# Row-sum path rebuilt on stacked weights with a two-column sum, q placement moved to one engine, prologue reordered

A Trainium2 kernel in raw Bass, reviewed for correctness before it was run.

## The reference

~~~python
import numpy as np
import jax
import jax.numpy as jnp
def _softmax(x, axis=-1):
    return jax.nn.softmax(x, axis=axis)
def _gelu(x):
    return jax.nn.gelu(x, approximate=True)
def _silu(x):
    return jax.nn.silu(x)
def _sigmoid(x):
    return jax.nn.sigmoid(x)
def _layernorm(x, axis=-1, eps=1e-05):
    m = jnp.mean(x, axis=axis, keepdims=True)
    v = jnp.var(x, axis=axis, keepdims=True)
    return (x - m) / jnp.sqrt(v + eps)
def _scatter_add(tgt, idx, src, axis=0):
    return tgt.at[idx].add(src)
def _segment_sum(src, seg, n):
    return jax.ops.segment_sum(src, seg, n)
kernel_name = 'mk_adaln_ffn_d1_seqx_r4_6cd185'
def setup_inputs(seed: int=0):
    np.random.seed(seed)
    _w = jnp.asarray
    def _rec_inputs():
        import jax
        import jax.numpy as jnp
        _rk = jax.random.key(seed)
        x = -7.109e-05 + 0.9999 * jax.random.normal(jax.random.fold_in(_rk, 1), (64, 64, 1024), jnp.float32)
        _lenS = 64 - jax.random.randint(jax.random.fold_in(_rk, 7), (64,), 0, max(1, 64 // 4) + 1, jnp.int32)
        _lenS2 = 64 - jax.random.randint(jax.random.fold_in(_rk, 8), (64,), 0, max(1, 64 // 4) + 1, jnp.int32)
        itok_B_0_15 = jax.random.randint(jax.random.fold_in(_rk, 11), (64,), 0, 16, jnp.int32)
        return (x, itok_B_0_15)
    x, itok_B_0_15 = _rec_inputs()
    def _L0_cond_setup():
        import jax, jax.numpy as jnp
        import numpy as np
        NUM_CONDITIONS = 16
        IN_CH = 64
        OUT_CH = 64
        B = 64
        T = 1024
        key = jax.random.key(seed)
        k_x, k_w, k_c = jax.random.split(key, 3)
        x = jax.random.normal(k_x, (B, IN_CH, T), dtype=jnp.float32)
        bound = float(np.sqrt(6.0 / IN_CH))
        weights = jax.random.uniform(k_w, (NUM_CONDITIONS, IN_CH, OUT_CH), dtype=jnp.float32, minval=-bound, maxval=bound)
        condition = jax.random.randint(k_c, (B,), 0, NUM_CONDITIONS, dtype=jnp.int64)
        return {'x': x, 'weights': weights, 'condition': condition}
    _L0_cond_all = _L0_cond_setup()
    _L0_cond_in = {k: v for k, v in _L0_cond_all.items() if k in ('weights',)}
    del _L0_cond_all
    def _L0_ffn_setup():
        import jax, jax.numpy as jnp
        import numpy as np
        IN_FEATURES = 1024
        def _dequantize(qweight, scale, zero_point):
            N, K_packed = qweight.shape
            groups = K_packed // 3
            p = qweight.reshape(N, groups, 3)
            v0 = p[:, :, 0] & 63
            v1 = p[:, :, 0] >> 6 & 63
            v2 = p[:, :, 1] & 63
            v3 = p[:, :, 2] & 63
            unpacked = jnp.stack([v0, v1, v2, v3], axis=2).reshape(N, groups * 4)
            unpacked = unpacked[:, :IN_FEATURES]
            return (unpacked.astype(jnp.float32) - zero_point) * scale
        key = jax.random.key(seed)
        k1, k2, k3, k4, k5 = jax.random.split(key, 5)
        x = jax.random.normal(k1, (8, 512, 1024), dtype=jnp.float32)
        qweight = jax.random.randint(k2, (1024, 768), 0, 1024, dtype=jnp.int32)
        weight_scale = jax.random.uniform(k3, (1024, 1), dtype=jnp.float32) * 0.02 + 0.001
        weight_zero_point = jax.random.uniform(k4, (1024, 1), dtype=jnp.float32) * 63.0
        bias = jax.random.normal(k5, (1024,), dtype=jnp.float32)
        return {'x': x, 'qweight': qweight, 'weight_scale': weight_scale, 'weight_zero_point': weight_zero_point, 'bias': bias}
    _L0_ffn_all = _L0_ffn_setup()
    _L0_ffn_in = {k: v for k, v in _L0_ffn_all.items() if k in ('qweight', 'weight_scale', 'weight_zero_point', 'bias')}
    del _L0_ffn_all
    return {'x': x, 'itok_B_0_15': itok_B_0_15, 'L0_cond_weights': _L0_cond_in['weights'], 'L0_ffn_qweight': _L0_ffn_in['qweight'], 'L0_ffn_weight_scale': _L0_ffn_in['weight_scale'], 'L0_ffn_weight_zero_point': _L0_ffn_in['weight_zero_point'], 'L0_ffn_bias': _L0_ffn_in['bias']}
def reference(x, itok_B_0_15, L0_cond_weights, L0_ffn_qweight, L0_ffn_weight_scale, L0_ffn_weight_zero_point, L0_ffn_bias):
    import jax
    import jax.numpy as jnp
    def _L0_cond_ref(x, weights, condition):
        import jax, jax.numpy as jnp
        import numpy as np
        NUM_CONDITIONS = 16
        IN_CH = 64
        OUT_CH = 64
        B = 64
        T = 1024
        W = weights[condition]
        return jnp.einsum('bct,bcd->bdt', x, W)
    def _L0_ffn_ref(x, qweight, weight_scale, weight_zero_point, bias):
        import jax, jax.numpy as jnp
        import numpy as np
        IN_FEATURES = 1024
        def _dequantize(qweight, scale, zero_point):
            N, K_packed = qweight.shape
            groups = K_packed // 3
            p = qweight.reshape(N, groups, 3)
            v0 = p[:, :, 0] & 63
            v1 = p[:, :, 0] >> 6 & 63
            v2 = p[:, :, 1] & 63
            v3 = p[:, :, 2] & 63
            unpacked = jnp.stack([v0, v1, v2, v3], axis=2).reshape(N, groups * 4)
            unpacked = unpacked[:, :IN_FEATURES]
            return (unpacked.astype(jnp.float32) - zero_point) * scale
        w = _dequantize(qweight, weight_scale, weight_zero_point)
        return jnp.einsum('bsk,nk->bsn', x, w) + bias
    x = x + _L0_ffn_ref(_L0_cond_ref(x, L0_cond_weights, itok_B_0_15), L0_ffn_qweight, L0_ffn_weight_scale, L0_ffn_weight_zero_point, L0_ffn_bias)
    return x
_drawn_inputs = setup_inputs
def setup_inputs(seed=0):
    import zlib
    import numpy as np
    out = dict(_drawn_inputs(seed))
    spreads = {}
    factors = {}
    for name, (base, spread) in spreads.items():
        noise = np.random.default_rng([zlib.crc32(name.encode()), seed]).standard_normal(out[name].shape)
        drawn = base * np.exp(spread * noise) if base else spread * noise
        out[name] = jnp.asarray(drawn.astype(out[name].dtype))
    for name, factor in factors.items():
        out[name] = (out[name] * factor).astype(out[name].dtype)
    return out
~~~

## The kernel before

This version passed the check below.

~~~python
from contextlib import ExitStack
import concourse.bass as bass
from concourse import mybir
ALU = mybir.AluOpType
ACT = mybir.ActivationFunctionType
F32 = mybir.dt.float32
F32R = mybir.dt.float32r
BF16 = mybir.dt.bfloat16
I32 = mybir.dt.int32
I16 = mybir.dt.int16
P = 128
WARMUP = 20
QCENTER = 32.0
QMASK = 63
QBITS = 6
def adaln_ffn(nc: bass.Bass, x, cond, weights, qweight, scale, zero, bias, out):
    B, C, K = x.shape
    NCOND, _, S = weights.shape
    N, KP = qweight.shape
    assert C == S == P // 2 and N == K
    G = KP // 3
    KT = K // P
    NT = N // P
    H = 2
    NH = N // H
    TILES = B // 2
    RING = 4
    LEAD = 3
    LOADLEAD = LEAD + RING
    TRIPS = TILES // RING
    assert TILES % RING == 0
    x_rows = x.rearrange("b c k -> (b c) k")
    out_rows = out.rearrange("b s n -> (b s) n")
    with ExitStack() as ctx:
        def sb(name, shape, dt):
            return ctx.enter_context(nc.sbuf_tensor(name, shape, dt))
        def psum(name, shape, dt):
            return ctx.enter_context(nc.psum_tensor(name, shape, dt))
        def sem(name):
            return ctx.enter_context(nc.semaphore(name))
        ids = sb("ids", [1, B], I32)
        x_sb = sb("x_sb", [P, RING, K], F32)
        w_sb = sb("w_sb", [P, RING, P], F32)
        y_hi = sb("y_hi", [P, RING, KT, P], F32R)
        y_lo = sb("y_lo", [P, RING, KT, P], F32R)
        qT = sb("qT", [P, KT, N], F32R)
        q_raw = sb("q_raw", [P, NT, KP], I32)
        q_int = sb("q_int", [P, 2, G, 4], I16)
        q_bf = sb("q_bf", [P, 4, K], BF16)
        ident = sb("ident", [P, P], BF16)
        scale_bc = sb("scale_bc", [P, N], F32)
        bias_bc = sb("bias_bc", [P, N], F32)
        zs_bc = sb("zs_bc", [P, N], F32)
        xsum = sb("xsum", [P, RING], F32)
        ysum = sb("ysum", [P, RING], F32)
        warm = sb("warm", [P, 512], BF16)
        junk = sb("junk", [P, K], BF16)
        resid = sb("resid", [P, RING, N], F32)
        o_sb = sb("o_sb", [P, 2, N], F32)
        y_ps = psum("y_ps", [P, 2, KT, P], F32)
        o_ps = psum("o_ps", [P, H, NH], F32)
        ysum_ps = psum("ysum_ps", [P, 512], F32)
        qt_ps = psum("qt_ps", [P, KT, P], BF16)
        qt_banks = [qt_ps[:, :, :], o_ps[:, 1, :].bitcast(BF16).rearrange("p (t n) -> p t n", t=KT)]
        ids_loaded = sem("ids_loaded")
        x_loaded = [sem(f"x_loaded{s}") for s in range(RING)]
        w_loaded = [sem(f"w_loaded{s}") for s in range(RING)]
        q_loaded = [sem(f"q_loaded{n}") for n in range(NT)]
        scale_loaded = sem("scale_loaded")
        zero_loaded = sem("zero_loaded")
        bias_loaded = sem("bias_loaded")
        w_zeroed = sem("w_zeroed")
        blank_ready = sem("blank_ready")
        ident_ready = sem("ident_ready")
        zs_part = sem("zs_part")
        q_part = sem("q_part")
        q_cast = sem("q_cast")
        qt_ps_ready = sem("qt_ps_ready")
        qt_ready = [sem(f"qt_ready{e}") for e in range(2)]
        warm_ready = sem("warm_ready")
        y_ps_ready = sem("y_ps_ready")
        y_hi_ready = sem("y_hi_ready")
        y_lo_ready = sem("y_lo_ready")
        xsum_ready = sem("xsum_ready")
        ysum_ps_ready = sem("ysum_ps_ready")
        ysum_ready = sem("ysum_ready")
        xbias_ready = sem("xbias_ready")
        resid_ready = sem("resid_ready")
        o_ps_ready = [sem(f"o_ps_ready{h}") for h in range(H)]
        scaled = [sem(f"scaled{h}") for h in range(H)]
        o_ready = [sem(f"o_ready{h}") for h in range(H)]
        o_stored = [[sem(f"o_stored{h}_{s}") for s in range(2)] for h in range(H)]
        block = ctx.enter_context(nc.Block())
        def x_arrived(eng, j, i):
            eng.wait_ge(x_loaded[j % RING], (i + j // RING + 1) * 16)
        @block.sync
        def _(sp):
            def load_x(j, i):
                t = i * RING + j
                sp.dma_start(x_sb[:, j % RING, :],
                             x_rows[bass.ds(t * P, P), :]).then_inc(x_loaded[j % RING], 16)
            def load_w(j, i):
                t = i * RING + j
                picked = [sp.value_load(ids[0:1, bass.ds(t * 2 + half, 1)], min_val=0, max_val=NCOND - 1)
                          for half in range(2)]
                for half in range(2):
                    rows = slice(half * S, (half + 1) * S)
                    sp.dma_start(w_sb[rows, j % RING, rows],
                                 weights[bass.ds(picked[half], 1), :, :].rearrange("a c s -> (a c) s")
                                 ).then_inc(w_loaded[j % RING], 16)
            def reload(j, i):
                old = i * RING + j - RING + 1
                sp.wait_ge(y_ps_ready, old * 2)
                sp.wait_ge(ysum_ps_ready, old)
                sp.wait_ge(xsum_ready, old)
                sp.wait_ge(xbias_ready, old)
                load_x(j, i)
                load_w(j, i)
            def store(j, i, h):
                t = i * RING + j
                sp.wait_ge(o_ready[h], t + 1)
                sp.dma_start(out_rows[bass.ds(t * P, P), h * NH:(h + 1) * NH],
                             o_sb[:, j % 2, h * NH:(h + 1) * NH]).then_inc(o_stored[h][j % 2], 16)
            def load_q(n):
                sp.dma_start(q_raw[:, n, :], qweight[n * P:(n + 1) * P, :]).then_inc(q_loaded[n], 16)
            def load_row(dst, src, s):
                sp.dma_start(dst[:], src.partition_broadcast(P)).then_inc(s, 16)
            sp.dma_start(ids[:], cond.rearrange("(a b) -> a b", a=1)).then_inc(ids_loaded, 16)
            load_x(0, 0)
            load_q(0)
            load_q(1)
            sp.wait_ge(ids_loaded, 16)
            sp.wait_ge(w_zeroed, 1)
            load_w(0, 0)
            load_x(1, 0)
            load_q(2)
            load_w(1, 0)
            load_q(3)
            load_row(scale_bc, scale.rearrange("n a -> (n a)"), scale_loaded)
            load_x(2, 0)
            load_q(4)
            load_w(2, 0)
            for n in range(5, NT):
                load_q(n)
            load_row(zs_bc, zero.rearrange("n a -> (n a)"), zero_loaded)
            load_row(bias_bc, bias, bias_loaded)
            load_x(3, 0)
            load_w(3, 0)
            for j in range(3):
                reload(j + RING, 0)
                store(j, 0, 0)
            for j in range(3):
                store(j, 0, 1)
                reload(j + LOADLEAD, 0)
            def step(j, i, loads=True):
                if loads:
                    reload(j + LOADLEAD, i)
                for h in range(H):
                    store(j, i, h)
            step(3, 0)
            with sp.Fori(1, TRIPS - 2) as i:
                for j in range(RING):
                    step(j, i)
            for t in range(TILES - 2 * RING, TILES):
                step(t % RING, t // RING, loads=t + LOADLEAD < TILES)
            for h in range(H):
                for s in range(2):
                    sp.wait_ge(o_stored[h][s], 16 * TILES // 2)
        @block.tensor
        def _(pe):
            def mix(j, i):
                t = i * RING + j
                slot = j % RING
                x_arrived(pe, j, i)
                pe.wait_ge(w_loaded[slot], (i + j // RING + 1) * 32)
                if not isinstance(t, int) or t >= 2:
                    pe.wait_ge(y_lo_ready, (t - 1) * 2)
                pe.wait_ge(xsum_ready, t + 1)
                if not isinstance(t, int) or t >= 1:
                    pe.wait_ge(ysum_ready, t)
                for kt in range(KT):
                    last = nc.tensor.matmul(y_ps[:, j % 2, kt, :], x_sb[:, slot, kt * P:(kt + 1) * P],
                                            w_sb[:, slot, :], start=True, stop=True)
                    if kt % (KT // 2) == KT // 2 - 1:
                        last.then_inc(y_ps_ready, 1)
                nc.tensor.matmul(ysum_ps[:, slot:slot + 1], w_sb[:, slot, :], xsum[:, slot:slot + 1],
                                 start=True, stop=True).then_inc(ysum_ps_ready, 1)
            def transpose_q(n):
                pe.wait_ge(q_cast, n + 1)
                if n >= 2:
                    pe.wait_ge(qt_ready[n % 2], n // 2)
                for kt in range(KT):
                    last = nc.tensor.transpose(qt_banks[n % 2][:, kt, :], q_bf[:, n % 4, kt * P:(kt + 1) * P],
                                               ident[:])
                last.then_inc(qt_ps_ready, 1)
            def linear(j, i, h):
                t = i * RING + j
                if h == 0:
                    pe.wait_ge(y_lo_ready, t * 2 + 2)
                if not isinstance(t, int) or t >= 1:
                    pe.wait_ge(scaled[h], t)
                for kt in range(KT):
                    for part in (y_hi, y_lo):
                        last = nc.tensor.matmul(o_ps[:, h, :], part[:, j % RING, kt, :],
                                                qT[:, kt, h * NH:(h + 1) * NH],
                                                start=(kt == 0 and part is y_hi),
                                                stop=(kt == KT - 1 and part is y_lo))
                last.then_inc(o_ps_ready[h], 1)
            def step(j, i, mixes=True):
                if mixes:
                    mix(j + LEAD, i)
                for h in range(H):
                    linear(j, i, h)
            pe.wait_ge(warm_ready, 1)
            for _ in range(WARMUP):
                nc.tensor.matmul(ysum_ps[:], warm[:, 0:P], warm[:], start=True, stop=True)
            mix(0, 0)
            pe.wait_ge(ident_ready, 1)
            transpose_q(0)
            transpose_q(1)
            mix(1, 0)
            transpose_q(2)
            transpose_q(3)
            for e in range(2):
                pe.wait_ge(qt_ready[e], NT // 4)
            linear(0, 0, 0)
            mix(2, 0)
            transpose_q(4)
            transpose_q(5)
            linear(1, 0, 0)
            transpose_q(6)
            transpose_q(7)
            linear(2, 0, 0)
            mix(3, 0)
            for e in range(2):
                pe.wait_ge(qt_ready[e], NT // 2)
            for j in range(3):
                linear(j, 0, 1)
                mix(j + RING, 0)
            for h in range(H):
                linear(3, 0, h)
            with pe.Fori(1, TRIPS - 1) as i:
                for j in range(RING):
                    step(j, i)
            for j in range(RING):
                step(j, TRIPS - 1, mixes=j + LEAD < RING)
        @block.scalar
        def _(act):
            def sum_x(j, i):
                x_arrived(act, j, i)
                if not isinstance(i, int) or i * RING + j >= RING:
                    act.wait_ge(ysum_ps_ready, i * RING + j - RING + 1)
                nc.scalar.activation(junk[:], x_sb[:, j % RING, :], ACT.Copy,
                                     accum_out=xsum[:, j % RING:j % RING + 1]).then_inc(xsum_ready, 1)
            def high(j, i):
                t = i * RING + j
                for half in range(2):
                    act.wait_ge(y_ps_ready, t * 2 + half + 1)
                    chunks = slice(half * KT // 2, (half + 1) * KT // 2)
                    nc.scalar.activation(y_hi[:, j % RING, chunks, :], y_ps[:, j % 2, chunks, :],
                                         ACT.Copy).then_inc(y_hi_ready, 1)
                act.wait_ge(ysum_ps_ready, t + 1)
                if not isinstance(t, int) or t >= RING:
                    act.wait_ge(resid_ready, t - RING + 1)
                nc.scalar.activation(ysum[:, j % RING:j % RING + 1], ysum_ps[:, j % RING:j % RING + 1],
                                     ACT.Copy).then_inc(ysum_ready, 1)
            def place_q(n):
                act.wait_ge(qt_ps_ready, n + 1)
                nc.scalar.activation(qT[:, :, n * P:(n + 1) * P], qt_banks[0], ACT.Copy).then_inc(qt_ready[0], 1)
            sum_x(0, 0)
            high(0, 0)
            place_q(0)
            sum_x(1, 0)
            place_q(2)
            high(1, 0)
            sum_x(2, 0)
            high(2, 0)
            place_q(4)
            place_q(6)
            sum_x(3, 0)
            high(3, 0)
            sum_x(4, 0)
            def step(j, i, highs=True, sums=True):
                if highs:
                    high(j + LEAD, i)
                if sums:
                    sum_x(j + LEAD + 1, i)
            for j in range(1, RING):
                step(j, 0)
            with act.Fori(1, TRIPS - 1) as i:
                for j in range(RING):
                    step(j, i)
            step(0, TRIPS - 1, sums=False)
        @block.vector
        def _(dve):
            def unpack_q(n):
                dve.wait_ge(q_loaded[n], 16)
                words = q_raw[:, n, :].bitcast(I16).rearrange("p (g w e) -> p g w e", w=3, e=2)
                to = q_int[:, n % 2, :, :]
                if n >= 2:
                    dve.wait_ge(q_cast, n - 1)
                nc.vector.tensor_scalar(to[:, :, 0], words[:, :, 0, 0], QMASK, None,
                                        ALU.bitwise_and).then_inc(q_part, 1)
                nc.vector.tensor_scalar(to[:, :, 1], words[:, :, 0, 0], QBITS, QMASK,
                                        ALU.logical_shift_right, ALU.bitwise_and).then_inc(q_part, 1)
                nc.vector.tensor_scalar(to[:, :, 2:4], words[:, :, 1:3, 0], QMASK, None,
                                        ALU.bitwise_and).then_inc(q_part, 1)
                dve.wait_ge(q_part, 3 * (n + 1))
                if n >= 4:
                    dve.wait_ge(qt_ps_ready, n - 3)
                nc.vector.tensor_scalar(q_bf[:, n % 4, :], to.rearrange("p g j -> p (g j)"), QCENTER, None,
                                        ALU.subtract).then_inc(q_cast, 1)
            def low(j, i):
                t = i * RING + j
                for half in range(2):
                    dve.wait_ge(y_hi_ready, t * 2 + half + 1)
                    chunks = slice(half * KT // 2, (half + 1) * KT // 2)
                    nc.vector.tensor_tensor(y_lo[:, j % RING, chunks, :], y_ps[:, j % 2, chunks, :],
                                            y_hi[:, j % RING, chunks, :].bitcast(F32),
                                            ALU.subtract).then_inc(y_lo_ready, 1)
            def residual(j, i):
                t = i * RING + j
                dve.wait_ge(xbias_ready, t + 1)
                dve.wait_ge(ysum_ready, t + 1)
                nc.vector.scalar_tensor_tensor(resid[:, j % RING, :], zs_bc[:], ysum[:, j % RING:j % RING + 1],
                                               resid[:, j % RING, :], ALU.mult, ALU.add).then_inc(resid_ready, 1)
            def scale_out(j, i, h):
                t = i * RING + j
                cols = slice(h * NH, (h + 1) * NH)
                dve.wait_ge(o_ps_ready[h], t + 1)
                if not isinstance(i, int):
                    dve.wait_ge(o_stored[h][j % 2], (i * (RING // 2) + j // 2) * 16)
                elif t >= 2:
                    dve.wait_ge(o_stored[h][j % 2], t // 2 * 16)
                nc.vector.tensor_tensor(o_sb[:, j % 2, cols], o_ps[:, h, :], scale_bc[:, cols],
                                        ALU.mult).then_inc(scaled[h], 1)
            def add_residual(j, i, h):
                t = i * RING + j
                cols = slice(h * NH, (h + 1) * NH)
                dve.wait_ge(scaled[h], t + 1)
                dve.wait_ge(resid_ready, t + 1)
                nc.vector.tensor_tensor(o_sb[:, j % 2, cols], o_sb[:, j % 2, cols],
                                        resid[:, j % RING, cols], ALU.add).then_inc(o_ready[h], 1)
            def finish(j, i, h):
                scale_out(j, i, h)
                add_residual(j, i, h)
            def place_q(n):
                dve.wait_ge(qt_ps_ready, n + 1)
                nc.vector.tensor_copy(qT[:, :, n * P:(n + 1) * P], qt_banks[1]).then_inc(qt_ready[1], 1)
            nc.vector.memset(warm[:], 0.0).then_inc(warm_ready, 1)
            unpack_q(0)
            unpack_q(1)
            low(0, 0)
            place_q(1)
            unpack_q(2)
            unpack_q(3)
            place_q(3)
            low(1, 0)
            unpack_q(4)
            dve.wait_ge(scale_loaded, 16)
            scale_out(0, 0, 0)
            unpack_q(5)
            unpack_q(6)
            low(2, 0)
            place_q(5)
            unpack_q(7)
            scale_out(1, 0, 0)
            dve.wait_ge(zero_loaded, 16)
            nc.vector.tensor_scalar(zs_bc[:], zs_bc[:], -1.0, QCENTER, ALU.mult, ALU.add).then_inc(zs_part, 1)
            dve.wait_ge(zs_part, 1)
            nc.vector.tensor_tensor(zs_bc[:], zs_bc[:], scale_bc[:], ALU.mult).then_inc(zs_part, 1)
            place_q(7)
            dve.wait_ge(zs_part, 2)
            for j in range(3):
                residual(j, 0)
                if j == 2:
                    scale_out(j, 0, 0)
                add_residual(j, 0, 0)
            low(3, 0)
            for j in range(3):
                finish(j, 0, 1)
                low(j + RING, 0)
            residual(3, 0)
            for h in range(H):
                finish(3, 0, h)
            def step(j, i, lows=True):
                if lows:
                    low(j + LEAD, i)
                residual(j, i)
                for h in range(H):
                    finish(j, i, h)
            with dve.Fori(1, TRIPS - 1) as i:
                for j in range(RING):
                    step(j, i)
            for j in range(RING):
                step(j, TRIPS - 1, lows=j + LEAD < RING)
        @block.gpsimd
        def _(pool):
            nc.gpsimd.memset(w_sb[:], 0.0).then_inc(w_zeroed, 1)
            nc.gpsimd.memset(ident[:], 0.0).then_inc(blank_ready, 1)
            pool.wait_ge(blank_ready, 1)
            nc.gpsimd.affine_select(out=ident[:], in_=ident[:], compare_op=ALU.not_equal, fill=1.0, base=0,
                                    pattern=[[-1, P]], channel_multiplier=1).then_inc(ident_ready, 1)
            pool.wait_ge(bias_loaded, 16)
            def add_bias(j, i):
                x_arrived(pool, j, i)
                if not isinstance(i, int) or i * RING + j >= RING:
                    for h in range(H):
                        pool.wait_ge(o_ready[h], i * RING + j - RING + 1)
                nc.gpsimd.tensor_tensor(resid[:, j % RING, :], x_sb[:, j % RING, :], bias_bc[:],
                                        ALU.add).then_inc(xbias_ready, 1)
            for j in range(RING):
                add_bias(j, 0)
            with pool.Fori(1, TRIPS) as i:
                for j in range(RING):
                    add_bias(j, i)
_INS = ['x', 'itok_B_0_15', 'L0_cond_weights', 'L0_ffn_qweight', 'L0_ffn_weight_scale',
        'L0_ffn_weight_zero_point', 'L0_ffn_bias']
def kernel(**inputs):
    import numpy as _np
    import concourse.bacc as _bacc
    from concourse import mybir as _mybir
    from concourse.bass_utils import run_bass_kernel_spmd as _run
    nc = _bacc.Bacc("TRN2", target_bir_lowering=False, num_devices=1)
    arrays, args = {}, []
    for name in _INS:
        a = _np.ascontiguousarray(inputs[name])
        arrays[f"in_{name}_dram"] = a
        args.append(nc.dram_tensor(f"in_{name}_dram", a.shape, _mybir.dt.from_np(a.dtype), kind="ExternalInput").ap())
    args.append(nc.dram_tensor("out_0_dram", inputs["x"].shape, _mybir.dt.float32, kind="ExternalOutput").ap())
    adaln_ffn(nc, *args)
    r = _run(nc, [arrays], core_ids=[0])
    return r.results[0]["out_0_dram"]
~~~

## The change

The correction sum `ysum` no longer goes through the block-diagonal `w_sb`. The two conditions' weights are also loaded stacked into `w_stack`, the row sums sit in a two-column `xsum` with zeros off the block, and one 64-row matmul gives both halves, which ScalarE copies to their partitions. Separating `sum_y` from `mix` lets the main mixing matmuls start without waiting for the row sums. All `place_q` copies move to ScalarE under a single `qt_ready`, which frees VectorE during the prologue for unpacking.

~~~diff
--- before.py
+++ after.py
@@ -50,9 +50,10 @@
         ident = sb("ident", [P, P], BF16)
         scale_bc = sb("scale_bc", [P, N], F32)
         bias_bc = sb("bias_bc", [P, N], F32)
         zs_bc = sb("zs_bc", [P, N], F32)
-        xsum = sb("xsum", [P, RING], F32)
+        w_stack = sb("w_stack", [P, RING, S], F32)
+        xsum = sb("xsum", [P, RING, 2], F32)
         ysum = sb("ysum", [P, RING], F32)
         warm = sb("warm", [P, 512], BF16)
         junk = sb("junk", [P, K], BF16)
         resid = sb("resid", [P, RING, N], F32)
@@ -64,20 +65,22 @@
         qt_banks = [qt_ps[:, :, :], o_ps[:, 1, :].bitcast(BF16).rearrange("p (t n) -> p t n", t=KT)]
         ids_loaded = sem("ids_loaded")
         x_loaded = [sem(f"x_loaded{s}") for s in range(RING)]
         w_loaded = [sem(f"w_loaded{s}") for s in range(RING)]
+        w_stacked = [sem(f"w_stacked{s}") for s in range(RING)]
         q_loaded = [sem(f"q_loaded{n}") for n in range(NT)]
         scale_loaded = sem("scale_loaded")
         zero_loaded = sem("zero_loaded")
         bias_loaded = sem("bias_loaded")
         w_zeroed = sem("w_zeroed")
+        xsum_zeroed = sem("xsum_zeroed")
         blank_ready = sem("blank_ready")
         ident_ready = sem("ident_ready")
         zs_part = sem("zs_part")
         q_part = sem("q_part")
         q_cast = sem("q_cast")
         qt_ps_ready = sem("qt_ps_ready")
-        qt_ready = [sem(f"qt_ready{e}") for e in range(2)]
+        qt_ready = sem("qt_ready")
         warm_ready = sem("warm_ready")
         y_ps_ready = sem("y_ps_ready")
         y_hi_ready = sem("y_hi_ready")
         y_lo_ready = sem("y_lo_ready")
@@ -107,13 +110,18 @@
                     rows = slice(half * S, (half + 1) * S)
                     sp.dma_start(w_sb[rows, j % RING, rows],
                                  weights[bass.ds(picked[half], 1), :, :].rearrange("a c s -> (a c) s")
                                  ).then_inc(w_loaded[j % RING], 16)
+                for half in range(2):
+                    rows = slice(half * S, (half + 1) * S)
+                    sp.dma_start(w_stack[rows, j % RING, :],
+                                 weights[bass.ds(picked[half], 1), :, :].rearrange("a c s -> (a c) s")
+                                 ).then_inc(w_stacked[j % RING], 16)
             def reload(j, i):
                 old = i * RING + j - RING + 1
                 sp.wait_ge(y_ps_ready, old * 2)
                 sp.wait_ge(ysum_ps_ready, old)
-                sp.wait_ge(xsum_ready, old)
+                sp.wait_ge(xsum_ready, old * 2)
                 sp.wait_ge(xbias_ready, old)
                 load_x(j, i)
                 load_w(j, i)
             def store(j, i, h):
@@ -133,10 +141,10 @@
             sp.wait_ge(w_zeroed, 1)
             load_w(0, 0)
             load_x(1, 0)
             load_q(2)
+            load_q(3)
             load_w(1, 0)
-            load_q(3)
             load_row(scale_bc, scale.rearrange("n a -> (n a)"), scale_loaded)
             load_x(2, 0)
             load_q(4)
             load_w(2, 0)
@@ -174,22 +182,26 @@
                 x_arrived(pe, j, i)
                 pe.wait_ge(w_loaded[slot], (i + j // RING + 1) * 32)
                 if not isinstance(t, int) or t >= 2:
                     pe.wait_ge(y_lo_ready, (t - 1) * 2)
-                pe.wait_ge(xsum_ready, t + 1)
-                if not isinstance(t, int) or t >= 1:
-                    pe.wait_ge(ysum_ready, t)
                 for kt in range(KT):
                     last = nc.tensor.matmul(y_ps[:, j % 2, kt, :], x_sb[:, slot, kt * P:(kt + 1) * P],
                                             w_sb[:, slot, :], start=True, stop=True)
                     if kt % (KT // 2) == KT // 2 - 1:
                         last.then_inc(y_ps_ready, 1)
-                nc.tensor.matmul(ysum_ps[:, slot:slot + 1], w_sb[:, slot, :], xsum[:, slot:slot + 1],
+            def sum_y(j, i):
+                t = i * RING + j
+                slot = j % RING
+                pe.wait_ge(w_stacked[slot], (i + j // RING + 1) * 32)
+                pe.wait_ge(xsum_ready, t * 2 + 2)
+                if not isinstance(t, int) or t >= 1:
+                    pe.wait_ge(ysum_ready, t * 2)
+                nc.tensor.matmul(ysum_ps[0:S, 2 * slot:2 * slot + 2], w_stack[:, slot, :], xsum[:, slot, :],
                                  start=True, stop=True).then_inc(ysum_ps_ready, 1)
             def transpose_q(n):
                 pe.wait_ge(q_cast, n + 1)
                 if n >= 2:
-                    pe.wait_ge(qt_ready[n % 2], n // 2)
+                    pe.wait_ge(qt_ready, n - 1)
                 for kt in range(KT):
                     last = nc.tensor.transpose(qt_banks[n % 2][:, kt, :], q_bf[:, n % 4, kt * P:(kt + 1) * P],
                                                ident[:])
                 last.then_inc(qt_ps_ready, 1)
@@ -208,36 +220,38 @@
                 last.then_inc(o_ps_ready[h], 1)
             def step(j, i, mixes=True):
                 if mixes:
                     mix(j + LEAD, i)
+                    sum_y(j + LEAD, i)
                 for h in range(H):
                     linear(j, i, h)
             pe.wait_ge(warm_ready, 1)
             for _ in range(WARMUP):
                 nc.tensor.matmul(ysum_ps[:], warm[:, 0:P], warm[:], start=True, stop=True)
             mix(0, 0)
+            sum_y(0, 0)
             pe.wait_ge(ident_ready, 1)
-            transpose_q(0)
-            transpose_q(1)
+            for n in range(NT // 2):
+                transpose_q(n)
             mix(1, 0)
-            transpose_q(2)
-            transpose_q(3)
-            for e in range(2):
-                pe.wait_ge(qt_ready[e], NT // 4)
+            pe.wait_ge(qt_ready, NT // 2)
             linear(0, 0, 0)
+            sum_y(1, 0)
             mix(2, 0)
+            sum_y(2, 0)
             transpose_q(4)
             transpose_q(5)
             linear(1, 0, 0)
             transpose_q(6)
             transpose_q(7)
             linear(2, 0, 0)
             mix(3, 0)
-            for e in range(2):
-                pe.wait_ge(qt_ready[e], NT // 2)
+            sum_y(3, 0)
+            pe.wait_ge(qt_ready, NT)
             for j in range(3):
                 linear(j, 0, 1)
                 mix(j + RING, 0)
+                sum_y(j + RING, 0)
             for h in range(H):
                 linear(3, 0, h)
             with pe.Fori(1, TRIPS - 1) as i:
                 for j in range(RING):
@@ -249,41 +263,55 @@
             def sum_x(j, i):
                 x_arrived(act, j, i)
                 if not isinstance(i, int) or i * RING + j >= RING:
                     act.wait_ge(ysum_ps_ready, i * RING + j - RING + 1)
-                nc.scalar.activation(junk[:], x_sb[:, j % RING, :], ACT.Copy,
-                                     accum_out=xsum[:, j % RING:j % RING + 1]).then_inc(xsum_ready, 1)
+                for half in range(2):
+                    rows = slice(half * C, (half + 1) * C)
+                    nc.scalar.activation(junk[rows, :], x_sb[rows, j % RING, :], ACT.Copy,
+                                         accum_out=xsum[rows, j % RING, half:half + 1]).then_inc(xsum_ready, 1)
             def high(j, i):
                 t = i * RING + j
                 for half in range(2):
                     act.wait_ge(y_ps_ready, t * 2 + half + 1)
                     chunks = slice(half * KT // 2, (half + 1) * KT // 2)
                     nc.scalar.activation(y_hi[:, j % RING, chunks, :], y_ps[:, j % 2, chunks, :],
                                          ACT.Copy).then_inc(y_hi_ready, 1)
+            def copy_ysum(j, i):
+                t = i * RING + j
                 act.wait_ge(ysum_ps_ready, t + 1)
                 if not isinstance(t, int) or t >= RING:
                     act.wait_ge(resid_ready, t - RING + 1)
-                nc.scalar.activation(ysum[:, j % RING:j % RING + 1], ysum_ps[:, j % RING:j % RING + 1],
-                                     ACT.Copy).then_inc(ysum_ready, 1)
+                for half in range(2):
+                    col = 2 * (j % RING) + half
+                    nc.scalar.activation(ysum[half * S:(half + 1) * S, j % RING:j % RING + 1],
+                                         ysum_ps[0:S, col:col + 1], ACT.Copy).then_inc(ysum_ready, 1)
             def place_q(n):
                 act.wait_ge(qt_ps_ready, n + 1)
-                nc.scalar.activation(qT[:, :, n * P:(n + 1) * P], qt_banks[0], ACT.Copy).then_inc(qt_ready[0], 1)
+                nc.scalar.activation(qT[:, :, n * P:(n + 1) * P], qt_banks[n % 2], ACT.Copy).then_inc(qt_ready, 1)
+            act.wait_ge(xsum_zeroed, 1)
             sum_x(0, 0)
             high(0, 0)
-            place_q(0)
+            copy_ysum(0, 0)
+            for n in range(NT // 2):
+                place_q(n)
+            high(1, 0)
             sum_x(1, 0)
-            place_q(2)
-            high(1, 0)
+            copy_ysum(1, 0)
             sum_x(2, 0)
             high(2, 0)
+            copy_ysum(2, 0)
             place_q(4)
+            place_q(5)
+            sum_x(3, 0)
             place_q(6)
-            sum_x(3, 0)
+            place_q(7)
             high(3, 0)
+            copy_ysum(3, 0)
             sum_x(4, 0)
             def step(j, i, highs=True, sums=True):
                 if highs:
                     high(j + LEAD, i)
+                    copy_ysum(j + LEAD, i)
                 if sums:
                     sum_x(j + LEAD + 1, i)
             for j in range(1, RING):
                 step(j, 0)
@@ -320,9 +348,9 @@
                                             ALU.subtract).then_inc(y_lo_ready, 1)
             def residual(j, i):
                 t = i * RING + j
                 dve.wait_ge(xbias_ready, t + 1)
-                dve.wait_ge(ysum_ready, t + 1)
+                dve.wait_ge(ysum_ready, t * 2 + 2)
                 nc.vector.scalar_tensor_tensor(resid[:, j % RING, :], zs_bc[:], ysum[:, j % RING:j % RING + 1],
                                                resid[:, j % RING, :], ALU.mult, ALU.add).then_inc(resid_ready, 1)
             def scale_out(j, i, h):
                 t = i * RING + j
@@ -343,34 +371,26 @@
                                         resid[:, j % RING, cols], ALU.add).then_inc(o_ready[h], 1)
             def finish(j, i, h):
                 scale_out(j, i, h)
                 add_residual(j, i, h)
-            def place_q(n):
-                dve.wait_ge(qt_ps_ready, n + 1)
-                nc.vector.tensor_copy(qT[:, :, n * P:(n + 1) * P], qt_banks[1]).then_inc(qt_ready[1], 1)
+            nc.vector.memset(xsum[:], 0.0).then_inc(xsum_zeroed, 1)
             nc.vector.memset(warm[:], 0.0).then_inc(warm_ready, 1)
-            unpack_q(0)
-            unpack_q(1)
+            for n in range(NT // 2):
+                unpack_q(n)
             low(0, 0)
-            place_q(1)
-            unpack_q(2)
-            unpack_q(3)
-            place_q(3)
             low(1, 0)
             unpack_q(4)
             dve.wait_ge(scale_loaded, 16)
             scale_out(0, 0, 0)
             unpack_q(5)
             unpack_q(6)
             low(2, 0)
-            place_q(5)
             unpack_q(7)
             scale_out(1, 0, 0)
             dve.wait_ge(zero_loaded, 16)
             nc.vector.tensor_scalar(zs_bc[:], zs_bc[:], -1.0, QCENTER, ALU.mult, ALU.add).then_inc(zs_part, 1)
             dve.wait_ge(zs_part, 1)
             nc.vector.tensor_tensor(zs_bc[:], zs_bc[:], scale_bc[:], ALU.mult).then_inc(zs_part, 1)
-            place_q(7)
             dve.wait_ge(zs_part, 2)
             for j in range(3):
                 residual(j, 0)
                 if j == 2:
~~~

## The check

The check is the build for the chip, then a run in the instruction-level simulator with its race detector on. The run must end, and the outputs must be finite and agree with the reference within bounds. The ways it can end:

A. it passes
B. a data race: two accesses to the same memory (SBUF, PSUM or DRAM) that nothing orders, a PSUM bank conflict among them
C. a semaphore race: a wait that different increments can meet, or an increment or clear that is not ordered with a wait and can change what the wait sees
D. deadlock or hang: instructions wait on each other for ever, whether the build finds the cycle, the simulator stops, or the run times out
E. NaN or inf turns up in an output or on the way
F. wrong values: finite, but they differ from the reference by more than the check allows
G. a read of memory that was never written or still holds another tile's data, or an access out of bounds
H. the build refuses the kernel: no space, an operand or instruction that the hardware rules do not allow, or a check of the builder such as low-precision accumulation
I. the chip stops the program with an error

## The review, before the run

**Algebra and layout.** `sum_y` computes `out[s, half] = sum_p w_stack[p, s] * xsum[p, half]`. Row `half*64+c` of `w_stack` holds `weights[picked[half]][c, :]`. `xsum` is nonzero only in column `half` for rows of that half, so each column is the old result for its half. `copy_ysum` sends column `2*slot+half` to rows `half*S:(half+1)*S`, matching the `(half, s)` rows of `o_ps`. The matmul stays fp32.

**Uninitialised reads.** The off-block entries of `xsum` come from `nc.vector.memset(xsum[:], 0.0)`. ScalarE waits for `xsum_zeroed` before its first `sum_x`, and PE waits for `xsum_ready`, so the zeros are ordered transitively. Two 64-row DMAs fill each `w_stack` slot completely, so it needs no memset. `ysum` gets all 128 rows from two copies.

**`w_stack` reuse.** The DMAs write it and `sum_y` reads it. `w_stacked[slot]` gains 32 per tile, and the wait is `(i + j // RING + 1) * 32`, reaching 256 at the eighth use. `reload` waits for `ysum_ps_ready >= old` with `old = t-3`, so `sum_y(t-4)` has finished. `w_sb` is now read only by `mix` and covered by `y_ps_ready`.

**`x_sb` and `xsum` reuse.** `sum_x` now makes two increments, and `reload` asks for `old * 2`, so both halves have read the slot. `sum_x(t)` waits for `ysum_ps_ready >= t-3` before overwriting its `xsum` slot. PE asks for `2t+2`.

**`ysum_ps` bank.** `sum_y(t)` waits for `ysum_ready >= 2t`, so both ScalarE copies of every earlier tile are done. `copy_ysum(t)` waits for `t+1`. PE and ScalarE never use this bank together. Every group is `start=True, stop=True`, so the bank-wide clearing on the Trainium skill's PSUM page harms nothing.

**`ysum`.** `residual` waits for `2t+2`. The overwrite waits for `resid_ready >= t-3`.

**Waits removed from `mix`.** The `y_ps` bank pair is still guarded by `y_lo_ready >= 2(t-1)`. `low` follows `high`, so both readers of tile `t-2` are done. `y_hi` and `y_lo` slots still rely on `mix(t)` following `linear(t-4)` on PE, including `mix(4)` after `linear(0,0,1)`.

**`qt_ready` as one counter.** Only ScalarE increments it, in order 0 to 7. `transpose_q(n)` waits for `n-1`, which means `place_q(n-2)` is done, the last reader of that bank. `linear(0,0,0)` waits for 4, covering `qT` columns 0 to 511. `linear(0,0,1)` follows `qt_ready >= 8`, so the aliased `o_ps[:, 1, :]` is free. `q_bf` has four slots, and `unpack_q(4)` waits for `qt_ps_ready >= 1`.

**Prologue deadlock.** This reordering deserves the least trust.
- PE runs `mix(0)`, `sum_y(0)`, transposes 0–3, `mix(1)`. ScalarE runs `sum_x(0)`, `high(0)`, `copy_ysum(0)`, `place_q(0..3)`, `high(1)`. Transpose 2 needs place 0, which needs only transpose 0.
- VectorE unpacks 0–3 without a PE wait, then `low(0)` releases `linear(0,0,0)`.
- `sum_y(1)` needs `sum_x(1)`, after `high(1)`, which `mix(1)` already released. `sum_y(2)` needs `copy_ysum(1)`, then `sum_x(2)`.
- Transpose 5 needs `unpack_q(5)`, behind `scale_out(0,0,0)`, whose `linear` was issued earlier. Transpose 6 needs place 4, behind `copy_ysum(2)`, and `sum_y(2)` precedes it.
- Transpose 7 needs `unpack_q(7)`, behind `low(2)`, and place 5. Both are released.
- `sum_y(3)` needs `sum_x(3)`, between places 5 and 6, and x tile 3 loads without a compute wait other than `w_zeroed`.

**Steady state.** `sum_y(t+3)` needs `sum_x(t+3)` and `copy_ysum(t+2)`, both from earlier ScalarE steps. ScalarE covers `high` and `copy_ysum` 0..31 and `sum_x` 0..31.

**Build limits.** SBUF is about 159 KiB per partition. PSUM remains 4+2+1+1 banks. About 50 semaphores are used. The 64-row operands start at partitions 0 or 64. The copy from rows 0–63 to 64–127 is a new operand form. Each operand takes its partitions from its own first dimension, as the Trainium skill's SBUF page describes, so a shift is expressible.

A 91%, B 2%, C 1%, D 2%, E 0.5%, F 1%, G 0.5%, H 1.5%, I 0.5%.

Forecast: A.

## The result

The version passed the check.

## Which parts matter

Each of these was run through the same check:

- the change without its part at lines 253 to 286 (from `nc.scalar.activation(junk[:], x_sb[:, j % RING, :], ACT.Copy,`) of the kernel before: was refused by the build ("AssertionError: activation accum_out must be a scalar (free_size=1), got 2 /   line 437, in kernel: adaln_ffn(nc, *args) /   line 261, in adaln_ffn: @block.scalar")

## Why

The pass agrees with the traced orders. The slips named below are readings of the code and were not run, except the one tied to the left-out part.

**Shape of `xsum`.** `xsum` became `[P, RING, 2]`, so the old slice `xsum[:, j % RING:j % RING + 1]` would have two free elements. The run without the ScalarE part shows this: the build stops with "activation accum_out must be a scalar (free_size=1), got 2". The new `accum_out=xsum[rows, j % RING, half:half + 1]` has one. That run settles only this coupling. It says nothing about the waits.

**Zeros beside the sums.** `sum_x` fills column `half` only on the rows of that half. The rest stays zero from `nc.vector.memset(xsum[:], 0.0)`, and ScalarE starts behind `act.wait_ge(xsum_zeroed, 1)`. Later trips rewrite only the same entries. Without the memset, the 128-row contraction would read unwritten entries.

**Doubled counts.** `sum_x` and `copy_ysum` each increment twice per tile.
- `pe.wait_ge(xsum_ready, t * 2 + 2)` asks for 4 at tile 1. The old `t + 1` would ask for 2, which tile 0 alone supplies, and the matmul could run beside the sums it reads.
- `dve.wait_ge(ysum_ready, t * 2 + 2)` asks for 6 at tile 2. The old form would ask for 3, while tiles 0 and 1 give 4. `residual(2, 0)` could then read a `ysum` slot not yet written.
- In `reload`, `old * 2` is also implied by `sp.wait_ge(ysum_ps_ready, old)`, because `sum_y` itself waited for both sums. That doubling is consistent but not the only guard.

**`w_stack`.** Two DMAs add 32 per use, and PE waits for the full 32 times the use number. `reload` issues the next pair only after `sum_y` of the tile four earlier has finished. Increments of a later use therefore cannot meet an earlier wait.

**Splitting `sum_y` from `mix`.** ScalarE now has `high(1, 0)` before `sum_x(1, 0)`. Had the `xsum_ready` wait stayed in `mix`, `mix(1, 0)` would wait for `sum_x(1, 0)`. That call stands behind `high(1, 0)`, which waits for `mix(1, 0)`, and this is a cycle. With the split, `mix(1, 0)` needs no row sum.

**Placement on one engine.** ScalarE has `copy_ysum(2, 0)` before `place_q(4)`. PE has `sum_y(2, 0)` before `transpose_q(6)`, which waits for `qt_ready` 5 and so for `place_q(4)`. With `sum_y(2, 0)` after `transpose_q(6)`, PE would stop at the transpose and ScalarE at `copy_ysum(2, 0)`, each waiting for the other.

**One `qt_ready`.** Only ScalarE increments it, in the order 0 to 7, so each count names one set of finished placements. Count 4 covers `qT` columns 0 to 511 for `linear(0, 0, 0)`. Count 8 frees the transpose bank that shares `o_ps[:, 1, :]` before `linear(0, 0, 1)`. If two engines shared this counter, a partial count, such as the 1 that `transpose_q(2)` waits for, would no longer say which placements were done.

**PSUM bank of `ysum_ps`.** `pe.wait_ge(ysum_ready, t * 2)` puts each `sum_y` after both copies of all earlier tiles. ScalarE also issues `sum_x(t)` after `copy_ysum(t-1)`, so which of the two the race detector needed is not settled.

**Not settled.** No run isolates the reordering, the split or the single counter, and no timing is shown.

## On a chip

The pass leaves open whether a ScalarE copy that reads PSUM partitions 0 to 63 and writes SBUF partitions 64 to 127 behaves the same on a chip. The Trainium skill's page "SBUF — State Buffer" says each operand takes its partitions from its own dim 0, but no measurement of such a shifted copy is shown, so the doubt rests on the code alone.

## The review in hindsight

The forecast was right. The step that decided it was the trace of the prologue in engine order, in particular "`sum_y(1)` needs `sum_x(1)`, after `high(1)`, which `mix(1)` already released", together with the doubled counts worked out for each wait.

One step was terse. "Transpose 2 needs place 0, which needs only transpose 0" does not repeat that, in the ScalarE order listed just before it, `place_q(0)` also stands behind `high(0, 0)` and `copy_ysum(0, 0)` on ScalarE. Both are released by `mix(0, 0)` and `sum_y(0, 0)`, which precede the transposes on PE, so the conclusion holds.

The review's point that `old * 2` protects `x_sb` is right; it does not add that the `ysum_ps_ready` wait already implies it. The partition-shifting copy was rightly picked out as a build risk, and the build accepted it.

## What to carry to other kernels

When a buffer's shape changes, revisit every slice that indexes it: here the old `accum_out` slice was refused by the build once `xsum` gained a dimension. When one producer becomes two increments per tile, recompute every wait on that semaphore at the first tiles, where an old threshold may be met by an earlier tile. When work moves between in-order engines, write out each engine's order and check that what each wait needs stands earlier on its own engine than anything blocked by the waiter.
